# A change to a kernel

A Trainium2 kernel in raw Bass. Each change is traced through the code before it is run; then its result is given, and at the end why.

## The inputs

The reference program's inputs, by name, type and shape:

~~~text
L0_attn_a_x: float32 [8, 512, 128]
L0_attn_a_time_mix_k: float32 [1, 1, 128]
L0_attn_a_time_mix_v: float32 [1, 1, 128]
L0_attn_a_time_mix_r: float32 [1, 1, 128]
L0_attn_a_time_decay: float32 [128]
L0_attn_a_time_first: float32 [128]
L0_attn_a_Wk: float32 [128, 128]
L0_attn_a_Wv: float32 [128, 128]
L0_attn_a_Wr: float32 [128, 128]
L0_attn_a_Wo: float32 [128, 128]
L0_attn_b_Wq: float32 [128, 128]
L0_attn_b_Wk: float32 [128, 128]
L0_attn_b_Wv: float32 [128, 128]
L0_ffn_W1: float32 [8, 128, 512]
L0_ffn_b1: float32 [8, 512]
L0_ffn_W2: float32 [8, 512, 128]
L0_ffn_b2: float32 [8, 128]
L0_ffn_Wr: float32 [128, 8]
L0_ffn_br: float32 [8]
L1_attn_a_wqk: float32 [128, 128]
L1_attn_a_bqk: float32 [128]
L1_attn_a_gamma: float32 [2, 128]
L1_attn_a_beta: float32 [2, 128]
L1_attn_a_wv: float32 [128, 128]
L1_attn_a_bv: float32 [128]
L1_attn_a_rel_bias: float32 [32]
L1_attn_b_in_proj_w: float32 [512, 128]
L1_attn_b_conv_w: float32 [256, 1, 4]
L1_attn_b_conv_b: float32 [256]
L1_attn_b_x_proj_w: float32 [40, 256]
L1_attn_b_dt_proj_w: float32 [256, 8]
L1_attn_b_dt_proj_b: float32 [256]
L1_attn_b_A_log: float32 [256, 16]
L1_attn_b_D: float32 [256]
L1_attn_b_out_proj_w: float32 [128, 256]
L1_ffn_gate: float32 [128, 8]
L1_ffn_W1: float32 [8, 128, 256]
L1_ffn_b1: float32 [8, 256]
L1_ffn_W2: float32 [8, 256, 128]
L1_ffn_b2: float32 [8, 128]
~~~

## The kernel

This version passes the check below. Parts that the changes do not touch are left out, as marked.

~~~python
from contextlib import ExitStack
import math
import concourse.bass as bass
from concourse import mybir
F32 = mybir.dt.float32
F32R = mybir.dt.float32r
ALU = mybir.AluOpType
ACT = mybir.ActivationFunctionType
AX_X = mybir.AxisListType.X
P = 128
BATCHES = 8
S = 512
TILES = S // P
EPS = 1e-5
BIG = 1e30
class Names:
    pass
def count(b, per, n):
    loop, constant = b
    return loop * (2 * per) + (constant * per + n)
def after(b, n):
    return b[0], b[1] + n
def credit(eng, sem, n):
    eng.nop().then_inc(sem, n)
class Steps:
    def __init__(self, eng, sem, per):
        self.eng, self.sem, self.per, self.n = eng, sem, per, 0
    def begin(self, b):
        assert self.n in (0, self.per), (self.n, self.per)
        self.b, self.n = b, 0
    def mark(self, instruction):
        self.n += 1
        instruction.then_inc(self.sem, 1)
    def need(self):
        self.eng.wait_ge(self.sem, count(self.b, self.per, self.n))
    def done(self, instruction):
        self.mark(instruction)
        self.need()
class Beside:
    def __init__(self, steps):
        self.steps = steps
        self.turn = next(steps)
    def until(self, turn):
        while self.turn <= turn:
            self.turn = next(self.steps, BATCHES * S)
def rows(b, tile=0, tiles=TILES):
    loop, constant = b
    return bass.ds(loop * (2 * S) + (constant * S + tile * P), tiles * P)
def by_tile(ap):
    return ap.rearrange("p (t d) -> p t d", t=TILES)
def over_batches(eng, body):
    with eng.Fori(0, BATCHES // 2) as loop:
        for half in range(2):
            body((loop, half))
def rounds(eng, body, roles=3):
    def straight(r):
        body(*[(0, r - n) if 0 <= r - n < BATCHES else None for n in range(roles)])
    before = roles - 1 + (BATCHES - roles + 1) % 2
    for r in range(before):
        straight(r)
    with eng.Fori(0, (BATCHES - before) // 2) as loop:
        for half in range(2):
            body(*[(loop, before + half - n) for n in range(roles)])
    for r in range(BATCHES, BATCHES + roles - 1):
        straight(r)
def take_statistics(dve, nc, m, s, b, stage, steps):
    loop, n = b
    first = loop * (2 * S) + n * S if n < 2 else (loop * 2 + n) % BATCHES * S
    if stage == 0:
        dve.wait_ge(s.x_loaded, 16 * (BATCHES - 1))
    dve.wait_ge(s.normed, count(b, 1, 8 * stage + 1))
    statistics_of(dve, nc, m, s, bass.ds(first, S), n % 2, steps)
def statistics_of(dve, nc, m, s, columns, h, steps):
# ... lines 74 to 77 left out
    even, odd, mv, half = m.bn[:, h, :, 0:3], m.bn[:, h, :, 3:6], m.mean_var[:, h], m.half_stats
    dve.tensor_tensor(half[:, 0, :], even[:, :, 1], odd[:, :, 1], ALU.add)
    dve.tensor_tensor(half[:, 1, :], even[:, :, 1], odd[:, :, 1], ALU.subtract)
    steps.done(dve.tensor_tensor(half[:, 2, :], even[:, :, 2], odd[:, :, 2], ALU.add))
    dve.tensor_scalar(mv[:, :, 0], half[:, 0, :], 0.5, None, ALU.mult)
    dve.scalar_tensor_tensor(half[:, 3, :], half[:, 1, :], 0.25, half[:, 1, :], ALU.mult, ALU.mult)
    steps.done(dve.tensor_scalar(half[:, 4, :], half[:, 2, :], 1.0 / P, EPS, ALU.mult, ALU.add))
# ... lines 85 to 98 left out
def transpose_batch(pe, nc, m, s, b, stage):
    pe.wait_ge(s.normed, count(b, 1, 8 * stage + 3))
    pe.wait_ge(s.xt, count(b, 1, 8 * stage + 1))
    for t in range(TILES):
        last = pe.transpose(m.bank[0][:, t * P:(t + 1) * P], m.xn[:, b[1] % 2, t * P:(t + 1) * P], m.ident[:, :])
    last.then_inc(s.transposed, 1)
def keep_transposed(act, nc, m, s, b, stage):
    act.wait_ge(s.transposed, count(b, 1, 8 * stage + 3))
    act.activation(m.xt[:, b[1] % 2, 1:S + 1], m.bank[0][:, :], ACT.Copy).then_inc(s.xt, 1)
def xt_ready(eng, s, b, stage):
    eng.wait_ge(s.xt, count(b, 1, 8 * stage + 2))
AHEAD = 6
def experts_tensor(pe, nc, m, s, f, stage):
    NB, E = f.blocks, 8
# ... lines 113 to 115 left out
    def first_layer(b, u, e):
        h = b[1] % 2
        if e == 0:
            pe.wait_ge(f.x_low, count(u, 1, 1))
        pe.wait_ge(f.split, 2 * E * f.use + 2 * e + 2)
        for j in range(NB):
            n = e * NB + j
            pe.wait_ge(f.hidden, count(u, E * NB, n + 1))
            out, block = m.bank[2 + n % 4][:, :], slice(j * P, (j + 1) * P)
            pe.matmul(out, f.w_high[:, e, block], f.xh[:, h, :], start=True, stop=False)
            pe.matmul(out, f.w_high[:, e, block], f.xl[:, h, :], start=False, stop=False)
            pe.matmul(out, f.w_low[:, e, block], f.xh[:, h, :], start=False, stop=True).then_inc(f.first, 1)
    def second_layer(b, u, e):
        pe.wait_ge(f.hidden, count(u, E * NB, (e + 1) * NB + 4))
        pe.wait_ge(f.added, count(u, outs, e + 1))
        out = m.bank[6 + (b[1] * outs + e) % 2]
        for t in range(TILES):
            for j in range(NB):
                last = pe.matmul(out[:, t * P:(t + 1) * P], f.hid[:, e % 2, j, t * P:(t + 1) * P],
                                 f.w2[:, (e * NB + j) * P:(e * NB + j + 1) * P], start=j == 0, stop=j == NB - 1)
        last.then_inc(f.out, 1)
    def logits(b, u):
        xt = m.xt[:, b[1] % 2, 1:S + 1]
        xt_ready(pe, s, b, stage)
        if b[1]:
            pe.wait_ge(f.gates_kept, count(u, 1, 0))
        for t in range(TILES):
            last = pe.matmul(m.bank[1][:, t * E:(t + 1) * E], xt[:, t * P:(t + 1) * P], f.wr[:, :], start=True, stop=True)
        last.then_inc(f.logits, 1)
    def second_biases(b, u):
        for t in range(TILES):
            last = pe.transpose(m.bank[1][0:E, t * P:(t + 1) * P], f.gates[:, b[1] % 2, t, :], m.ident[:, :])
        last.then_inc(f.gates_turned, 1)
        pe.wait_ge(f.gates_kept, count(u, 1, 2))
        pe.wait_ge(f.added, count(u, outs, E + 1))
        out = m.bank[6 + (b[1] * outs + E) % 2]
        for t in range(TILES):
            last = pe.matmul(out[:, t * P:(t + 1) * P], m.gates_t[0:E, t * P:(t + 1) * P], f.b2[:, :], start=True, stop=True)
        last.then_inc(f.out, 1)
    def body(new, now):
        v = after(new, BATCHES * f.use) if new else None
        if not now:
            transpose_batch(pe, nc, m, s, new, stage)
# ... lines 159 to 175 left out
def experts_scalar(act, nc, m, s, f, stage):
    NB, E = f.blocks, 8
# ... lines 178 to 181 left out
    def keep(b):
        act.wait_ge(s.transposed, count(b, 1, 8 * stage + 3))
        act.activation(f.xh[:, b[1] % 2, :], m.bank[0][:, :], ACT.Copy).then_inc(f.x_high, 1)
        keep_transposed(act, nc, m, s, b, stage)
    def exponentials(v):
        act.wait_ge(f.shifted, count(v, 1, 1))
        act.activation(m.r_exp[:, :], m.r_d[:, :], ACT.Exp).then_inc(f.exps, 1)
    def body(new, now):
        v = after(new, BATCHES * f.use) if new else None
        if not now:
            keep(new)
# ... lines 193 to 195 left out
        for e in range(E):
# ... lines 197 to 199 left out
            for j in range(NB):
                n = e * NB + j
                act.wait_ge(f.first, count(u, E * NB, n + 1))
                act.activation(f.hid[:, e % 2, j, :], m.bank[2 + n % 4][:, :], f.func,
                               bias=f.b1[:, n:n + 1]).then_inc(f.hidden, 1)
        if new:
            exponentials(v)
# ... lines 207 to 209 left out
def experts_pool(pool, nc, m, s, f, stage):
    normalise(pool, nc, m, s, (0, 1), stage)
    with pool.Fori(0, BATCHES // 2 - 1) as loop:
        for n in range(2, 4):
            normalise(pool, nc, m, s, (loop, n), stage)
def experts_vector(dve, nc, m, s, f, stage):
    E = 8
# ... lines 217 to 221 left out
    def wide(column):
        return column.unsqueeze(2).to_broadcast([P, TILES, E])
    order = m.order[:, :].rearrange("p (t e) -> p t e", e=E)
    def first_largest(source, hot, peak, top):
        steps.done(dve.tensor_tensor(hot, source, wide(peak), ALU.is_equal))
        steps.done(dve.tensor_tensor(hot, hot, order, ALU.mult))
        steps.done(dve.reduce_max(top, hot, AX_X))
        steps.done(dve.tensor_tensor(hot, hot, wide(top), ALU.is_equal))
    def x_rest(b, u):
        h = b[1] % 2
        dve.wait_ge(f.x_high, count(u, 1, 1))
        xt_ready(dve, s, b, stage)
        dve.tensor_tensor(f.xl[:, h, :], m.xt[:, h, 1:S + 1], f.xh[:, h, :].bitcast(F32), ALU.subtract).then_inc(f.x_low, 1)
    def split(e):
        dve.tensor_copy(f.w_high[:, e, :], f.w1[:, e, :]).then_inc(f.split, 1)
        dve.wait_ge(f.split, 2 * E * f.use + 2 * e + 1)
        dve.tensor_tensor(f.w_low[:, e, :], f.w1[:, e, :], f.w_high[:, e, :].bitcast(F32), ALU.subtract).then_inc(f.split, 1)
    def route(b, u):
# ... lines 240 to 259 left out
        else:
# ... lines 261 to 271 left out
            steps.done(dve.reduce_sum(total, ex, AX_X))
            steps.done(dve.tensor_scalar(total, total, 1e-12, None, ALU.max))
            steps.done(dve.reciprocal(total, total))
            dve.tensor_tensor(gates, ex, wide(total), ALU.mult).then_inc(f.gates_made, 1)
# ... lines 276 to 330 left out
def rwkv_scalar(act, nc, m, s, f, stage):
    act.wait_ge(f.decayed, 1)
    def body(new, now, late, done):
# ... lines 334 to 347 left out
        if now:
            act.wait_ge(f.less, count(now, 2, 2))
            act.wait_ge(f.less_pool, count(now, 2, 2))
            act.activation(f.e[:, h, 0, :], f.d[:, 0, :], ACT.Exp, bias=f.decay[:, 1:2]).then_inc(f.exps, 1)
            act.activation(f.e[:, h, 1:4, :], f.d[:, 1:4, :], ACT.Exp).then_inc(f.exps, 1)
        if new:
# ... lines 354 to 426 left out
NHEADS, HD = 16, 8
HALF_HEADS = NHEADS // 2
PAIRS = [(i, j) for i in range(3) for j in range(3)]
ONES = len(PAIRS) * HD
SLOTS = 16
RING = 3 + SLOTS * TILES
TAKE_QK = 4
STACKS = 16 * (2 * len(PAIRS) + 1)
def ring(b, n):
    return count(b, RING, 2 + n), 2 + (b[1] + n) % 2
def score_place(slot, tile, with_qk):
    n = 1 + slot * TILES + tile
    return n + 2 if slot >= TAKE_QK and with_qk else n
def heads_fill(pool, s, f, stage):
    pool.wait_ge(s.normed, BATCHES * stage + 3)
    pool.memset(f.qs[64:P, :, :, :], 0.0).then_inc(f.stack_cleared, 1)
    pool.wait_ge(f.stack_cleared, 1)
    pool.memset(f.ks[64:P, :, :, :], 1.0).then_inc(f.stack_cleared, 1)
    pool.wait_ge(f.stack_cleared, 2)
# ... lines 446 to 449 left out
    def take_qk(new, now):
        transpose_batch(pe, nc, m, s, new, stage)
        xt_ready(pe, s, new, stage)
        for n, w in ((0, f.wq), (1, f.wk)):
            value, bank = ring(now, 17 + n) if now else (n, 2 + n)
            pe.wait_ge(f.ring_read, value + 1)
            pe.matmul(m.bank[bank][:, :], w[:, :], m.xt[:, new[1] % 2, 1:S + 1], start=True, stop=True).then_inc(f.ring_made, 1)
    def take_v(now):
        value, bank = ring(now, 0)
        xt = m.xt[:, now[1] % 2, 1:S + 1]
        pe.wait_ge(f.ring_read, value + 1)
        for t in range(TILES):
            last = pe.matmul(m.bank[bank][:, t * P:(t + 1) * P], xt[:, t * P:(t + 1) * P], f.wv[:, :], start=True, stop=True)
        last.then_inc(f.ring_made, 1)
    def scores(now, head, tile, with_qk):
        value, bank = ring(now, score_place(head, tile, with_qk))
        h = now[1] % 2
        pe.wait_ge(f.ring_read, value + 1)
        pe.matmul(m.bank[bank][:, :], f.qs[:, h, head, tile * P:(tile + 1) * P], f.ks[:, h, head, :],
                  start=True, stop=True).then_inc(f.ring_made, 1)
    def shifted_scores(b, slot, n):
        group, tile, h = slot // 4, slot % 4, b[1] % 2
        pe.wait_ge(f.exps, count(b, 2 * SLOTS, 2 * slot + n + 1))
        for j in (2 * n, 2 * n + 1):
            head = 4 * group + j
            last = pe.matmul(m.bank[4 + j][:, :], f.ks[:, h, head, tile * P:(tile + 1) * P], f.qs[:, h, head, :],
                             start=True, stop=True)
        last.then_inc(f.scored, 1)
    def weighted_sums(b, slot):
        group, tile, h = slot // 4, slot % 4, b[1] % 2
        if tile == 0:
            pe.wait_ge(f.out_kept, count(b, 4, group + 1))
        pe.wait_ge(f.exps, count(b, 2 * SLOTS, 2 * slot + 2 + 2))
        for j in range(4):
            last = pe.matmul(m.bank[1][32 * j:32 * j + 32, :], f.v[:, h, tile, 4 * group + j, :], f.p[:, slot % 2, j, :],
                             start=tile == 0, stop=tile == 3)
        last.then_inc(f.summed, 1)
    def turn_maxima(b, half):
        pe.wait_ge(f.half_maxima, count(b, 2, half + 1))
        for t in range(TILES):
            last = pe.transpose(m.bank[0][0:HALF_HEADS, t * P:(t + 1) * P],
                                f.maxima[:, t, half * HALF_HEADS:(half + 1) * HALF_HEADS], m.ident[:, :])
        last.then_inc(f.maxima_turned, 1)
    def turn_sums(b, group):
        pe.wait_ge(f.out_kept, count(b, 4, group + 1 + 1))
        for t in range(TILES):
            last = pe.transpose(m.bank[0][:, t * P:(t + 1) * P], f.o[:, t * P:(t + 1) * P], m.ident[:, :])
        last.then_inc(f.turned, 1)
# ... lines 498 to 540 left out
    def highs(new, now):
        keep_transposed(act, nc, m, s, new, stage)
        if new[1]:
            for half in range(2):
                act.wait_ge(f.stacked[half], count(new, STACKS, 0))
        for n in range(2):
            value, bank = ring(now, 17 + n) if now else (n, 2 + n)
            act.wait_ge(f.ring_made, value + 1)
            act.activation(f.part[:, n, 0, :], m.bank[bank][:, :], ACT.Copy).then_inc(f.highs, 1)
    def minus_maxima(b, half):
        act.wait_ge(f.maxima_turned, count(b, 2, half + 1))
        if half or b[1]:
            act.wait_ge(f.lowered[1 - half], count(b, 48, 48 * half))
        act.activation(f.less[:, 0, :], m.bank[0][0:HALF_HEADS, :], ACT.Copy, scale=-1.0).then_inc(f.less_highs, 1)
# ... lines 555 to 572 left out
    def keep_sums(b, group):
        act.wait_ge(f.summed, count(b, SLOTS, 2 + 4 * group + 4))
        act.wait_ge(f.turned, count(b, 4, group + 1))
        act.activation(f.o[:, :], m.bank[1][:, :], ACT.Copy).then_inc(f.out_kept, 1)
# ... lines 577 to 581 left out
    def rests(new, now):
        for n in range(2):
            value, bank = ring(now, 17 + n) if now else (n, 2 + n)
            dve.wait_ge(f.highs, count(new, 2, n + 1))
            dve.tensor_tensor(f.rest[:, n, :], m.bank[bank][:, :], f.part[:, n, 0, :], ALU.subtract).then_inc(f.ring_read, 1)
    def keep_v(now):
        value, bank = ring(now, 0)
        dve.wait_ge(f.ring_made, value + 1)
        dve.tensor_copy(f.v[:, now[1] % 2, :, :, 0:HD], m.bank[bank][:, :].rearrange("p (t h d) -> p t h d", t=TILES, h=NHEADS)
                        ).then_inc(f.ring_read, 1)
    def maxima(now, head, with_qk):
        for tile in range(TILES):
            value, bank = ring(now, score_place(head, tile, with_qk))
            dve.wait_ge(f.ring_made, value + 1)
            dve.reduce_max(f.maxima[:, tile, head:head + 1], m.bank[bank][:, :], AX_X).then_inc(f.ring_read, 1)
        if head % HALF_HEADS == HALF_HEADS - 1:
            dve.wait_ge(f.ring_read, value + 1 + 2)
            dve.nop().then_inc(f.half_maxima, 1)
    def rest_of_maxima(b, half):
        dve.wait_ge(f.less_highs, count(b, 2, half + 1))
        dve.scalar_tensor_tensor(f.less_rest[:, :], m.bank[0][0:HALF_HEADS, :], -1.0, f.less[:, 0, :],
                                 ALU.mult, ALU.subtract).then_inc(f.less_rests, 1)
    def add_sums(b, group):
        o = m.bank[0][:, :].rearrange("p (t j c) -> p t j c", t=TILES, j=4)
        x = m.x[:, rows(b)].rearrange("p (t h d) -> p t h d", t=TILES, h=NHEADS)[:, :, 4 * group:4 * group + 4, :]
        dve.wait_ge(f.turned, count(b, 4, group + 1 + 1))
        steps.b, steps.n = b, 2 * group
        steps.done(dve.reciprocal(f.inverse[:, :, :], o[:, :, :, HD]))
        steps.done(dve.tensor_tensor(f.mean[:, :, :, :], o[:, :, :, 0:HD], f.inverse[:, :, :].unsqueeze(3).to_broadcast([P, TILES, 4, HD]),
                                     ALU.mult))
        dve.tensor_tensor(x, f.mean[:, :, :, :], x, ALU.add).then_inc(f.added, 1)
        dve.wait_ge(f.added, count(b, 4, group + 2))
# ... lines 614 to 639 left out
    def less(b, half):
        pool.wait_ge(f.less_rests, count(b, 2, half + 1))
        pool.tensor_tensor(f.less[:, 1, :], f.less_rest[:, :], f.zero[0:HALF_HEADS, :].to_broadcast([HALF_HEADS, S]), ALU.add).then_inc(f.less_middles, 1)
        pool.wait_ge(f.less_middles, count(b, 2, half + 1))
        pool.tensor_tensor(f.less[:, 2, :], f.less_rest[:, :], f.less[:, 1, :], ALU.subtract).then_inc(f.less_parted, 1)
# ... lines 645 to 663 left out
    def stack(b, half):
        h, heads = b[1] % 2, slice(half * HALF_HEADS, (half + 1) * HALF_HEADS)
        free = sp.to_reg(count(b, 2 * SLOTS, SLOTS * (half + 1)))
        sp.wait_ge(f.parted, count(b, 1, 1))
        sp.wait_ge(f.scored, free)
        rows_of = slice(half * HALF_HEADS * HD, (half + 1) * HALF_HEADS * HD)
        for pair, parts in enumerate(PAIRS):
            for n, stacked in ((0, f.qs), (1, f.ks)):
                sp.dma_start(stacked[pair * HD:(pair + 1) * HD, h, heads, :],
                             f.part[rows_of, n, parts[n], :]).then_inc(f.stacked[half], 16)
        sp.dma_start(f.qs[ONES:ONES + 3, h, heads, :], f.nothing[0:3, :].unsqueeze(1).to_broadcast([3, HALF_HEADS, S])).then_inc(f.stacked[half], 16)
    def lower(b, half):
        h, heads = b[1] % 2, slice(half * HALF_HEADS, (half + 1) * HALF_HEADS)
        sp.wait_ge(f.less_parted, count(b, 2, half + 1))
        for part in range(3):
            sp.dma_start(f.qs[ONES + part:ONES + part + 1, h, heads, :], f.less[:, part, :]).then_inc(f.lowered[half], 16)
    def body(new, now, former):
        if former:
            lower(former, 1)
        if new:
            stack(new, 0)
        if now:
            lower(now, 0)
        if new:
            stack(new, 1)
# ... lines 689 to 691 left out
DEVIATION = math.sqrt(0.25 * math.pi)
TINY = 2.0 ** -24
CENTRE = math.sqrt(0.5)
STARTS = [sum(S - i * P for i in range(j)) for j in range(TILES + 1)]
PAIRED = STARTS[TILES]
# ... lines 697 to 729 left out
def laplace_scalar(act, nc, m, s, f, stage):
    steps = Steps(act, f.scalar_steps, 1)
    def body(new, now, late, done):
        if new:
# ... lines 734 to 736 left out
            if new[1]:
                act.wait_ge(f.queries, count(new, 1, 0))
            act.activation(f.sq[:, :], m.bank[2][:, :], ACT.Sigmoid, bias=f.bqk[:, :]).then_inc(f.gates, 1)
            act.wait_ge(f.values_biased, count(new, 1, 1))
            if late:
# ... lines 742 to 757 left out
def laplace_vector(dve, nc, m, s, f, stage):
# ... lines 759 to 762 left out
    def body(new, now, late, done):
# ... lines 764 to 794 left out
        if late:
            dve.wait_ge(f.halves, count(late, 1, 1))
            dve.tensor_scalar(f.p[:, :], g, 0.5, None, ALU.add).then_inc(f.weights, 1)
            dve.wait_ge(f.weights, count(late, 2, 1))
            for j in range(TILES):
# ... lines 800 to 815 left out
HALVES, GROUPS, STATES = 2, 16, 16
NG = HALVES * GROUPS
JUST = P // GROUPS
TAPS = 4
SMALL_EXP = 2.0 ** -7
QUAD = 4
KEPT = 7
def channel_group(i):
    return i % 4 * 4 + i // 4
def mamba_tensor(pe, nc, m, s, f, stage):
    def spread(b, n):
        half, g = divmod(n, GROUPS)
        h = b[1] % 2
        chosen = f.choose[:, channel_group(g), :]
        pe.wait_ge(f.decays, count(b, NG, n + 1))
        pe.matmul(m.bank[2 + n % 2][:, :], chosen, f.high[:, h, 0, half, :], start=True, stop=False)
        pe.matmul(m.bank[2 + n % 2][:, :], chosen, f.low[:, h, 0, half, :], start=False, stop=True).then_inc(f.spread, 1)
        pe.wait_ge(f.driven, count(b, NG, n + 1))
        pe.matmul(m.bank[4 + n % 2][:, :], chosen, f.high[:, h, 1, half, :], start=True, stop=False)
        pe.matmul(m.bank[4 + n % 2][:, :], chosen, f.low[:, h, 1, half, :], start=False, stop=True).then_inc(f.spread, 1)
    def add_states(b, first):
        half, within = first // GROUPS, first % GROUPS // QUAD
        if within == 0:
            pe.wait_ge(f.ended, count(b, HALVES, half + 1))
        pe.wait_ge(f.weighed, count(b, NG, first + QUAD + 8))
        for n in range(first, first + QUAD):
            quarter = n % 4
            last = pe.matmul(m.bank[6 + half][32 * quarter:32 * quarter + 32, :], f.gather[:, within, :], f.hc[:, n % 8, :],
                             start=within == 0, stop=within == 3)
        last.then_inc(f.summed, 1)
    def prepare(b, former):
        h = b[1] % 2
        xt = f.xt[:, h, :]
        yield 0
        if b[1]:
            pe.wait_ge(f.biased, count(b, 2, 0))
        transpose_batch(pe, nc, m, s, b, stage)
        yield 2
        xt_ready(pe, s, b, stage)
        for half in range(HALVES):
            for tap in range(TAPS):
                yield 2 + 2 * half + tap // 2
                last = pe.matmul(m.bank[1 - half][:, :], f.w_tap[:, half, tap, :], xt[:, tap:tap + S], start=tap == 0, stop=tap == TAPS - 1)
            last.then_inc(f.inner, 1)
        yield 7
        if former:
            result(former, b)
        for part in range(HALVES):
            yield 8 + 2 * part
            pe.wait_ge(f.kept, count(b, KEPT, 2))
            if part and former:
                pe.wait_ge(f.added, count(former, 1, 2))
            pe.matmul(m.bank[part][:, :], f.w_in[:, 2 + part, :], xt[:, TAPS - 1:], start=True, stop=True).then_inc(f.inner, 1)
        yield 10
        pe.wait_ge(f.x_made, count(b, 2, 2))
        pe.wait_ge(f.kept, count(b, KEPT, 3))
        for half in range(HALVES):
            last = pe.matmul(m.bank[0][0:JUST, :], f.w_dt[:, half, :], f.x[:, h, half, :], start=half == 0, stop=half == 1)
        last.then_inc(f.projected, 1)
        for n in range(2):
            for half in range(HALVES):
                yield 12 + 2 * n + half
                if half == 0:
                    pe.wait_ge(f.kept, count(b, KEPT, 4 + n))
                last = pe.matmul(m.bank[1 - n][:, :], f.w_bc[:, half, n, :], f.x[:, h, half, :], start=half == 0, stop=half == 1)
            last.then_inc(f.projected, 1)
        for half in range(HALVES):
            yield 16 + half
            pe.wait_ge(f.kept, count(b, KEPT, 6 + half))
            pe.matmul(m.bank[1 - half][:, :], f.w_delta[:, half, :], f.dt[:, :], start=True, stop=True).then_inc(f.delta_made, 1)
    def result(b, new):
        pe.wait_ge(f.gated, count(b, 1, 1))
        pe.wait_ge(f.added, count(b, 1, 1))
        if new:
            pe.wait_ge(f.kept, count(new, KEPT, 2))
        else:
            pe.wait_ge(f.biased, 2 * BATCHES)
        for t in range(TILES):
            for half in range(HALVES):
                last = pe.matmul(m.bank[1][:, t * P:(t + 1) * P], f.y[:, half, t * P:(t + 1) * P], f.w_out[:, half, :],
                                 start=half == 0, stop=half == 1)
        last.then_inc(f.out, 1)
    def body(new, now, former):
        steps = Beside(prepare(new, former)) if new else None
        for n in range(NG):
            if now:
                if n == 0:
                    pe.wait_ge(f.highs, count(now, 2, 2))
                    pe.wait_ge(f.lows, count(now, 2, 2))
                spread(now, n)
            if steps:
                steps.until(n)
            if former and n == 2:
                add_states(former, NG - QUAD)
            if now and n >= 6 and n % QUAD == 2:
                add_states(now, n - 6)
            if former and not new and n == 8:
                result(former, None)
    pe.wait_ge(f.chosen, 1)
    pe.wait_ge(f.taps_folded, 2 * TAPS)
    pe.wait_ge(f.padded, 1)
    rounds(pe, body)
def mamba_scalar(act, nc, m, s, f, stage):
    credit(act, f.decays, 2)
    act.activation(f.rates[:, :], f.rates[:, :], ACT.Exp).then_inc(f.rate_exps, 1)
    act.wait_ge(f.rates_ready, 1)
    steps = Steps(act, f.scalar_steps, 2)
    def prepare(b):
        h = b[1] % 2
        yield 1
        act.wait_ge(s.transposed, count(b, 1, 8 * stage + 3))
        act.activation(f.xt[:, h, TAPS - 1:], m.bank[0][:, :], ACT.Copy).then_inc(s.xt, 1)
        for half in range(HALVES):
            yield 4 + 2 * half
            act.wait_ge(f.inner, count(b, 4, half + 1))
            act.activation(f.x_tanh[:, half, :], m.bank[1 - half][:, :], ACT.Tanh, bias=f.taps[:, half, TAPS:TAPS + 1])
            act.activation(f.conv[:, half, :], m.bank[1 - half][:, :], ACT.Identity, bias=f.taps[:, half, TAPS:TAPS + 1]).then_inc(f.kept, 1)
        for half in range(HALVES):
            yield 9 + 2 * half
            act.wait_ge(f.inner, count(b, 4, half + 3))
            act.activation(f.z_half[:, half, :], m.bank[half][:, :], ACT.Copy, scale=0.5)
            act.activation(f.z_tanh[:, half, :], m.bank[half][:, :], ACT.Tanh, scale=0.5).then_inc(f.kept, 1)
        yield 12
        act.wait_ge(f.projected, count(b, 3, 1))
        act.activation(f.dt[:, :], m.bank[0][0:JUST, :], ACT.Copy).then_inc(f.kept, 1)
        if b[1] >= 2:
            act.wait_ge(f.weighed, count(b, NG, 8 - NG))
            act.wait_ge(f.driven, count(b, NG, 2 - NG))
        for n in range(2):
            yield 14 + 2 * n
            act.wait_ge(f.projected, count(b, 3, n + 2))
            act.activation(f.bc[:, h, n, :], m.bank[1 - n][:, :], ACT.Copy).then_inc(f.kept, 1)
        yield 18
        act.wait_ge(f.biased, count(b, 2, 2))
        steps.begin(b)
        steps.mark(act.activation(f.small[:, :, :], f.v[:, :, :], ACT.Abs))
        yield 19
        steps.need()
        steps.mark(act.activation(f.small[:, :, :], f.small[:, :, :], ACT.Exp, scale=-1.0))
        yield 20
        steps.need()
        act.activation(f.delta[:, :, :], f.small[:, :, :], ACT.Ln, bias=f.one[:, :]).then_inc(f.logs, 1)
        yield 26
        act.wait_ge(f.deltas, count(b, 1, 1))
        act.activation(f.high[:, h, 0, :, :], f.delta[:, :, :], ACT.Copy).then_inc(f.highs, 1)
        yield 28
        act.wait_ge(f.inputs, count(b, 1, 1))
        act.activation(f.high[:, h, 1, :, :], f.du[:, :, :], ACT.Copy).then_inc(f.highs, 1)
    def body(new, now, former):
        beside = Beside(prepare(new)) if new else None
        for n in range(NG):
            if now:
                half, g = divmod(n, GROUPS)
                act.wait_ge(f.spread, count(now, 2 * NG, 2 * n + 1))
                act.wait_ge(f.states, count(now, NG, n + 1))
                col = half * GROUPS + channel_group(g)
                act.activation(f.keep[:, n % 4, :], m.bank[2 + n % 2][:, :], ACT.Exp,
                               scale=f.rates[:, col:col + 1]).then_inc(f.decays, 1)
            if beside:
                beside.until(n)
    rounds(act, body)
def mamba_vector(dve, nc, m, s, f, stage):
    dve.wait_ge(f.rate_exps, 1)
    dve.memset(f.one[:, :], 1.0)
    dve.tensor_scalar(f.taps[:, :, :], f.taps[:, :, :], 0.5, None, ALU.mult).then_inc(f.taps_halved, 1)
    dve.wait_ge(f.raw_loaded, 16)
    dve.tensor_copy(f.choose[:, :, :], f.raw).then_inc(f.chosen, 1)
    dve.tensor_scalar(f.rates[:, :], f.rates[:, :], -1.0, None, ALU.mult).then_inc(f.rates_ready, 1)
    dve.wait_ge(f.taps_halved, 1)
    dve.wait_ge(f.wide_loaded, 16)
    for half in range(HALVES):
        for tap in range(TAPS):
            dve.scalar_tensor_tensor(f.w_tap[:, half, tap, :], f.w_in[:, half, :], 0.5, f.wide_taps[:, half, tap, :], ALU.mult, ALU.mult).then_inc(f.taps_folded, 1)
    dve.wait_ge(f.chosen, 1)
    dve.wait_ge(f.rates_ready, 1)
    credit(dve, f.driven, 2)
    credit(dve, f.states, 4)
    credit(dve, f.ended, 2)
    credit(dve, f.added, 1)
    steps = Steps(dve, f.steps, 3)
    series = Steps(dve, f.series_steps, 4)
    def prepare(b, former):
        h = b[1] % 2
        for half in range(HALVES):
            yield 5 + 2 * half
            dve.wait_ge(f.kept, count(b, KEPT, half + 1))
            dve.scalar_tensor_tensor(f.x[:, h, half, :], f.x_tanh[:, half, :], 1.0, f.conv[:, half, :], ALU.add, ALU.mult).then_inc(f.x_made, 1)
        yield 12
        dve.wait_ge(f.kept, count(b, KEPT, 4))
        dve.scalar_tensor_tensor(f.z[:, h, :, :], f.z_tanh[:, :, :], 1.0, f.z_half[:, :, :], ALU.add, ALU.mult)
        for half in range(HALVES):
            yield 17 + half
            dve.wait_ge(f.delta_made, count(b, 2, half + 1))
            if half == 0:
                dve.wait_ge(f.x_made, count(b, 2, 2))
            dve.tensor_scalar(f.v[:, half, :], m.bank[1 - half][:, :], f.delta_bias[:, half:half + 1], None, ALU.add).then_inc(f.biased, 1)
        e, t = f.small[:, :, :], f.series[:, :, :]
        yield 21
        dve.wait_ge(f.logs, count(b, 1, 1))
        series.begin(b)
        dve.tensor_scalar(f.is_small[:, :, :], e, SMALL_EXP, None, ALU.is_lt)
        series.mark(dve.tensor_scalar(t, e, 1.0 / 3, -0.5, ALU.mult, ALU.add))
        yield 22
        series.need()
        series.mark(dve.tensor_tensor(t, t, e, ALU.mult))
        yield 23
        series.need()
        series.mark(dve.scalar_tensor_tensor(t, t, 1.0, e, ALU.add, ALU.mult))
        yield 24
        series.need()
        yield 25
        series.mark(dve.copy_predicated(f.delta[:, :, :], f.is_small[:, :, :], t))
        series.need()
        dve.scalar_tensor_tensor(f.delta[:, :, :], f.v[:, :, :], 0.0, f.delta[:, :, :], ALU.max, ALU.add).then_inc(f.deltas, 1)
        yield 26
        dve.wait_ge(f.deltas, count(b, 1, 1))
        dve.tensor_tensor(f.du[:, :, :], f.delta[:, :, :], f.x[:, h, :, :], ALU.mult).then_inc(f.inputs, 1)
        for n, whole in ((0, f.delta), (1, f.du)):
            yield 27 + 2 * n
            dve.wait_ge(f.highs, count(b, 2, n + 1))
            dve.tensor_tensor(f.low[:, h, n, :, :], whole[:, :, :], f.high[:, h, n, :, :].bitcast(F32), ALU.subtract).then_inc(f.lows, 1)
    def drive(b, n):
        dve.wait_ge(f.spread, count(b, 2 * NG, 2 * n + 2))
        dve.tensor_tensor(f.drive[:, n % 4, :], m.bank[4 + n % 2][:, :], f.bc[:, b[1] % 2, 0, :], ALU.mult).then_inc(f.driven, 1)
    def scan(b, n):
        dve.wait_ge(f.decays, count(b, NG, n + 1 + 2))
        dve.wait_ge(f.driven, count(b, NG, n + 1 + 2))
        dve.wait_ge(f.weighed, count(b, NG, n + 5))
        dve.tensor_tensor_scan(f.state[:, n % 4, :], f.keep[:, n % 4, :], f.drive[:, n % 4, :], 0.0,
                               ALU.mult, ALU.add).then_inc(f.states, 1)
    def end(b, half):
        dve.wait_ge(f.summed, count(b, NG // QUAD, (half + 1) * GROUPS // QUAD))
        if half == 0 and b[1]:
            dve.wait_ge(f.out, count(b, 1, 0))
        dve.scalar_tensor_tensor(f.y[:, half, :], f.x[:, b[1] % 2, half, :], f.skip[:, half:half + 1], m.bank[6 + half][:, :],
                                 ALU.mult, ALU.add).then_inc(f.ended, 1)
    def body(new, now, former):
        beside = Beside(prepare(new, former)) if new else None
        for n in range(NG):
            if now:
                drive(now, n)
            if former and n == 0:
                scan(former, NG - 1)
            if now and n:
                scan(now, n - 1)
            if former:
                if n == 4:
                    end(former, 1)
                if n == 5:
                    dve.wait_ge(f.ended, count(former, HALVES, 2 + 2))
                    dve.tensor_tensor(f.y[:, :, :], f.y[:, :, :], f.z[:, former[1] % 2, :, :], ALU.mult).then_inc(f.gated, 1)
                if n == 9:
                    dve.wait_ge(f.out, count(former, 1, 1))
                    dve.tensor_tensor(m.x[:, rows(former)], m.bank[1][:, :], m.x[:, rows(former)], ALU.add).then_inc(f.added, 1)
            if beside:
                beside.until(n)
            if now and n == 20:
                end(now, 0)
            if new and n == 12:
                if former:
                    dve.wait_ge(f.added, count(former, 1, 2))
                steps.begin(new)
                take_statistics(dve, nc, m, s, after(new, 1), stage, steps)
    rounds(dve, body)
def mamba_pool(pool, nc, m, s, f, stage):
    credit(pool, f.weighed, 8)
    def body(ahead, new, now, former):
        for n in range(NG):
            if ahead and ahead[1] and n == 20:
                normalise(pool, nc, m, s, ahead, stage)
            if now:
                pool.wait_ge(f.states, count(now, NG, n + 1 + 4))
                if now[1] or n >= 8:
                    pool.wait_ge(f.summed, count(now, NG // QUAD, n // QUAD - 1))
                pool.tensor_tensor(f.hc[:, n % 8, :], f.state[:, n % 4, :], f.bc[:, now[1] % 2, 1, :], ALU.mult).then_inc(f.weighed, 1)
    pool.memset(f.xt[:, :, 0:TAPS - 1], 0.0).then_inc(f.padded, 1)
    rounds(pool, body, 4)
def mamba_sync(sp, nc, a, f):
    sp.dma_start(f.raw, a["choose"]).then_inc(f.raw_loaded, 16)
    sp.dma_start(f.wide_taps, a["wide_taps"].partition_broadcast(P)).then_inc(f.wide_loaded, 16)
RWKV, HEADS, LAPLACE, MAMBA, TOP1, TOP2 = "rwkv heads laplace mamba top1 top2".split()
STAGES = [RWKV, TOP1, HEADS, TOP1, LAPLACE, TOP2, MAMBA, TOP2]
WINDOW = S + P
def laplace_buffers(tmp, f):
    f.q, f.k, f.sq, f.qk = (tmp("lap_" + n, [P, S]) for n in "q k sq qk".split())
    f.v, f.vb, f.sv = (tmp("lap_" + n, [P, 2, S]) for n in "v vb sv".split())
    f.y, f.size, f.sign, f.g, f.inverse = (tmp("lap_" + n, [P, 2, PAIRED]) for n in "y size sign g inverse".split())
    f.p = tmp("lap_p", [P, PAIRED])
def laplace_constants(nc, a, sb, sem, loads, setup, m):
# ... lines 1105 to 1116 left out
    loads += [(f.wqk[:, :], a["wqk"]), (f.wv[:, :], a["wv"]), (f.bqk[:, :], a["bqk"]), (f.gb[:, :], a["gb"]),
              (f.bv[:, :], a["bv"].partition_broadcast(P)), (f.causal[:, :], a["causal"]),
              (buckets[:, :], a["buckets"]), (table[:, :], a["table"])]
    scratch = nc.dram_tensor("bias_rows", (P * WINDOW,), F32)
    half = WINDOW // 2
    def look_up(pe):
        for n in range(2):
            last = pe.matmul(m.bank[6 + n][0:1, 0:half], table[:, :], buckets[:, n * half:(n + 1) * half], start=True, stop=True)
        last.then_inc(f.row, 1)
        pe.wait_ge(f.row_kept, 1)
    def scale(dve):
        dve.wait_ge(f.row, 1)
        for n in range(2):
            last = dve.tensor_scalar(row[:, n * half:(n + 1) * half], m.bank[6 + n][0:1, 0:half],
                                     math.sqrt(P) / DEVIATION, -CENTRE / DEVIATION, ALU.mult, ALU.add)
        last.then_inc(f.row_kept, 1)
    def skew(sp):
        sp.wait_ge(f.row_kept, 1)
        sp.dma_start(bass.AP(tensor=scratch, offset=0, ap=[[WINDOW, P], [1, WINDOW]]), row[0:1, :].unsqueeze(1).to_broadcast([1, P, WINDOW])).then_inc(f.rows_stored, 16)
        sp.wait_ge(f.rows_stored, 16)
        sp.dma_start(f.toeplitz[:, :], bass.AP(tensor=scratch, offset=P - 1, ap=[[WINDOW - 1, P], [1, S]])).then_inc(f.skewed, 16)
    setup.late_tensor.append(look_up)
    setup.late_vector.append(scale)
    setup.late_sync.append(skew)
    return f
def rwkv_memory(nc, a, sb, tmp, sem, loads, setup, m):
    f = Names()
    f.weights_mixed, f.decayed, f.kvr, f.mixed, f.added, f.out = (
        sem("rwkv_" + n) for n in "weights_mixed decayed kvr mixed added out".split())
    f.less, f.less_pool, f.exps, f.below, f.logs, f.inverses, f.steps = (
        sem("rwkv_" + n) for n in "less less_pool exps below logs inverses steps".split())
    f.maxima, f.tops, f.sums, f.scaled, f.decay_exp, f.mixes, f.prepared = (
        sem("rwkv_" + n) for n in "maxima tops sums scaled decay_exp mixes prepared".split())
    f.terms, f.ahead_steps, f.k_kept, f.vr_kept = (sem("rwkv_" + n) for n in "terms ahead_steps k_kept vr_kept".split())
    f.w_now, f.w_before, f.wo = sb("w_now", [P, 3, P]), sb("w_before", [P, 3, P]), sb("wo", [P, P])
    f.mix, f.unmix, f.decay, f.first = sb("mix", [P, 3]), sb("unmix", [P, 3]), sb("decay", [P, 2]), sb("first", [P, 1])
    f.k, f.vr = tmp("rwkv_k", [P, 2, S]), tmp("rwkv_vr", [P, 2, 2, S])
    f.largest, f.sum_w, f.sum_wv = (tmp(n, [P, 2, S + 1]) for n in ("largest", "sum_w", "sum_wv"))
    f.top, f.ev, f.num, f.den, f.log, f.inverse, f.rw = (tmp("rwkv_" + n, [P, S]) for n in "top ev num den log inverse rw".split())
    f.d, f.e, f.ew = tmp("less", [P, 4, S]), tmp("exps", [P, 2, 4, S]), tmp("rwkv_ew", [P, 2, S])
    loads += [(f.w_now[:, :, :], a["wkvr"]), (f.wo[:, :], a["wo"]), (f.mix[:, :], a["mix"]), (f.decay[:, 0:1], a["decay"]),
              (f.first[:, :], a["first"])]
    def decay_scalar(act):
        act.activation(f.decay[:, 1:2], f.decay[:, 0:1], ACT.Exp).then_inc(f.decay_exp, 1)
    def mix_vector(dve):
        dve.wait_ge(f.decay_exp, 1)
        dve.tensor_scalar(f.decay[:, 1:2], f.decay[:, 1:2], -1.0, None, ALU.mult).then_inc(f.decayed, 1)
        dve.tensor_scalar(f.unmix[:, :], f.mix[:, :], -1.0, 1.0, ALU.mult, ALU.add).then_inc(f.mixes, 1)
        dve.wait_ge(f.mixes, 1)
        for n in range(3):
            dve.tensor_scalar(f.w_before[:, n, :], f.w_now[:, n, :], f.unmix[:, n:n + 1], None, ALU.mult).then_inc(f.weights_mixed, 1)
        dve.wait_ge(f.weights_mixed, 3)
        for n in range(3):
            dve.tensor_scalar(f.w_now[:, n, :], f.w_now[:, n, :], f.mix[:, n:n + 1], None, ALU.mult).then_inc(f.weights_mixed, 1)
        dve.memset(f.largest[:, :, 0:1], -BIG)
        dve.memset(f.sum_w[:, :, 0:1], 0.0)
        dve.memset(f.sum_wv[:, :, 0:1], 0.0).then_inc(f.prepared, 1)
        dve.wait_ge(f.prepared, 1)
        dve.wait_ge(f.decayed, 1)
    setup.scalar.append(decay_scalar)
    setup.vector.append(mix_vector)
    return f
def mamba_memory(nc, a, sb, tmp, sem, loads):
    f = Names()
    f.decays, f.spread, f.driven, f.weighed, f.summed, f.inner, f.x_made = (
        sem("mamba_" + n) for n in "decays spread driven weighed summed inner x_made".split())
    f.kept, f.projected, f.ended, f.delta_made, f.highs, f.lows, f.gated = (
        sem("mamba_" + n) for n in "kept projected ended delta_made highs lows gated".split())
    f.added, f.out, f.chosen, f.rates_ready, f.scalar_steps, f.biased, f.logs = (
        sem("mamba_" + n) for n in "added out chosen rates_ready scalar_steps biased logs".split())
    f.deltas, f.inputs, f.states, f.steps, f.series_steps, f.rate_exps, f.raw_loaded = (
        sem("mamba_" + n) for n in "deltas inputs states steps series_steps rate_exps raw_loaded".split())
    f.wide_loaded, f.taps_halved, f.taps_folded, f.padded = (
        sem("mamba_" + n) for n in "wide_loaded taps_halved taps_folded padded".split())
    f.w_in, f.w_dt, f.w_bc = sb("w_in", [P, 4, P]), sb("w_dt", [P, HALVES, JUST]), sb("w_bc", [P, HALVES, 2, P])
    f.w_delta, f.w_out = sb("w_delta", [JUST, HALVES, P]), sb("w_out", [P, HALVES, P])
    f.taps, f.delta_bias, f.skip = sb("taps", [P, HALVES, TAPS + 1]), sb("delta_bias", [P, HALVES]), sb("skip", [P, HALVES])
    f.rates, f.one, f.gather = sb("rates", [P, NG]), sb("one", [P, 1]), sb("gather", [P, 4, 32])
    f.choose, f.w_tap = tmp("choose", [P, GROUPS, P], F32R), tmp("w_tap", [P, HALVES, TAPS, P])
    f.xt = tmp("m_xt", [P, 2, TAPS - 1 + S])
    f.x, f.z = (tmp("m_" + n, [P, 2, HALVES, S]) for n in "xz")
    f.conv, f.x_tanh, f.z_half, f.z_tanh, f.y = (tmp("m_" + n, [P, HALVES, S]) for n in "conv x_tanh z_half z_tanh y".split())
    f.v, f.small, f.delta, f.series, f.du = f.conv, f.x_tanh, f.z_half, f.z_tanh, f.z_tanh
    f.is_small = tmp("is_small", [P, HALVES, S], mybir.dt.uint32)
    f.high, f.low = tmp("high", [P, 2, 2, HALVES, S], F32R), tmp("low", [P, 2, 2, HALVES, S], F32R)
    f.dt, f.bc = tmp("dt", [JUST, S]), tmp("bc", [P, 2, 2, S])
    f.keep, f.drive, f.state = (tmp("m_" + n, [P, 4, S]) for n in "keep drive state".split())
    f.hc = tmp("m_hc", [P, 2 * QUAD, S])
    f.raw = f.keep[:, :, :].rearrange("p a (b c) -> p (a b) c", c=P)
    f.wide_taps = f.conv[:, :, :].rearrange("p h (t c) -> p h t c", t=TAPS)
    loads += [(f.w_in[:, :, :], a["w_in"]), (f.w_dt[:, :, :], a["w_dt"]), (f.w_bc[:, :, :, :], a["w_bc"]),
              (f.w_delta[:, :, :], a["w_delta"]), (f.w_out[:, :, :], a["w_out"]), (f.taps[:, :, :], a["taps"]),
              (f.delta_bias[:, :], a["delta_bias"]), (f.skip[:, :], a["skip"]), (f.rates[:, :], a["a_log"]),
              (f.gather[:, :, :], a["gather"])]
    return f
def heads_weights(a, sb, sem, loads):
    f = Names()
    f.scored, f.summed, f.turned, f.ring_read, f.ring_made, f.exps, f.out_kept = (
        sem("heads_" + n) for n in "scored summed turned ring_read ring_made exps out_kept".split())
    f.half_maxima, f.maxima_turned, f.highs, f.less_highs, f.steps, f.ahead_steps, f.less_rests = (
        sem("heads_" + n) for n in "half_maxima maxima_turned highs less_highs steps ahead_steps less_rests".split())
    f.added, f.middles, f.parted, f.less_middles, f.less_parted, f.stacked0, f.stacked1 = (
        sem("heads_" + n) for n in "added middles parted less_middles less_parted stacked0 stacked1".split())
    f.lowered0, f.lowered1, f.cleared, f.stack_cleared = (
        sem("heads_" + n) for n in "lowered0 lowered1 cleared stack_cleared".split())
    f.stacked, f.lowered = (f.stacked0, f.stacked1), (f.lowered0, f.lowered1)
    f.zeroed = sem("heads_zeroed")
    f.wq, f.wk, f.wv = (sb("h_w" + n, [P, P]) for n in "qkv")
    loads += [(f.wq[:, :], a["h_wq"]), (f.wk[:, :], a["h_wk"]), (f.wv[:, :], a["h_wv"])]
    return f
def heads_buffers(tmp, f):
    BF16 = mybir.dt.bfloat16
    f.part, f.rest = tmp("part", [P, 2, 3, S], BF16), tmp("rest", [P, 2, S])
    f.less, f.less_rest = tmp("h_less", [HALF_HEADS, 3, S], BF16), tmp("less_rest", [HALF_HEADS, S])
    f.p, f.o = tmp("h_p", [P, 2, 4, S]), tmp("h_o", [P, S])
    f.maxima, f.inverse, f.mean = tmp("maxima", [P, TILES, NHEADS]), tmp("h_inverse", [P, TILES, 4]), tmp("h_mean", [P, TILES, 4, HD])
    f.zero = tmp("zero", [P, 1])
    f.nothing = tmp("nothing", [4, S], BF16)
    f.v = tmp("h_v", [P, 2, TILES, NHEADS, 32])
    f.qs, f.ks = (tmp(n, [P, 2, NHEADS, S], BF16) for n in ("qs", "ks"))
def build(nc, a, out, stages):
    ctx = ExitStack()
    with ctx:
        def sem(name):
            return ctx.enter_context(nc.semaphore(name))
        def into(stack):
            return lambda name, shape, dtype=F32: stack.enter_context(nc.sbuf_tensor(name, shape, dtype))
        sb = into(ctx)
        m = Names()
        m.banks = ctx.enter_context(nc.psum_tensor("banks", [P, 8, 512], F32))
        m.bank = [m.banks[:, i, :] for i in range(8)]
        m.x = sb("x", [P, BATCHES * S])
        m.ident = sb("ident", [P, P])
        m.minus_half = sb("minus_half", [P, TILES])
        m.bn = sb("bn", [P, 2, TILES, 6])
        m.mean_var = sb("mean_var", [P, 2, TILES, 2])
        m.half_stats = sb("half_stats", [P, 5, TILES])
        m.rstd = sb("rstd", [P, 2, TILES])
        m.xn = sb("xn", [P, 2, S])
        m.xt = sb("xt", [P, 2, S + 1])
        m.order = sb("order", [P, TILES * 8])
        m.r_l, m.r_d, m.r_exp, m.r_hot, m.r_two = (sb(n, [P, TILES * 8]) for n in ("r_l", "r_d", "r_exp", "r_hot", "r_two"))
        m.r_col = sb("r_col", [P, 3, TILES])
        m.gates = sb("gates", [P, 2, TILES, 8])
        m.gates_t = sb("gates_t", [8, S])
        s = Names()
        s.first_loaded, s.x_loaded = sem("s_first_loaded"), sem("s_x_loaded")
        s.loaded, s.filled, s.stats, s.rstd, s.centred, s.normed, s.transposed = (
            sem("s_" + n) for n in "loaded filled stats rstd centred normed transposed".split())
# ... lines 1266 to 1271 left out
        loads.append((m.order[:, :], a["order"]))
        plans = [None] * len(stages)
        setup = Names()
        setup.vector, setup.scalar, setup.late_tensor, setup.late_vector, setup.late_sync = [], [], [], [], []
# ... lines 1276 to 1345 left out
        def between(eng, n):
            eng.drain().then_inc(s.stage, 1)
            eng.wait_ge(s.stage, 4 * (n + 1))
        late = max([n + 1 for n, kind in enumerate(stages) if kind in (RWKV, TOP1, HEADS)], default=0)
        filling = stages.index(HEADS) - 1 if HEADS in stages else None
        all_loaded = 1 if stages[0] == RWKV and len(stages) > 1 else 0
        def arrived(eng, kind, n):
            if n == all_loaded:
                eng.wait_ge(s.loaded, 16 * len(loads))
            if kind in (TOP2, MAMBA) and late_loads:
                eng.wait_ge(s.late, 16 * len(late_loads))
# ... lines 1357 to 1389 left out
        def _(pe):
            pe.wait_ge(s.first_loaded, 16 * len(first_loads))
            credit(pe, s.transposed, 2)
            for n, (f, tensor, _, _, _) in enumerate(plans):
                arrived(pe, stages[n], n)
                if n == all_loaded:
                    for do in setup.late_tensor:
                        do(pe)
                tensor(pe, nc, m, s, f, n)
                between(pe, n)
        @block.scalar
        def _(act):
            act.wait_ge(s.first_loaded, 16 * len(first_loads))
            act.wait_ge(s.filled, 1)
            credit(act, s.xt, 1)
            for do in setup.scalar:
                do(act)
            for n, (f, _, scalar, _, _) in enumerate(plans):
                arrived(act, stages[n], n)
                scalar(act, nc, m, s, f, n)
                between(act, n)
# ... lines 1411 to 1443 left out
def lay_out(i, np):
    def f(v):
        return np.ascontiguousarray(np.asarray(v))
    d = {"x": f(i["L0_attn_a_x"]), "ident": np.eye(P, dtype=np.float32)}
    d["order"] = f(np.tile(np.arange(8, 0, -1, dtype=np.float32), (P, TILES)))
# ... lines 1449 to 1455 left out
    d["bv"] = f(np.tile(np.asarray(i["L1_attn_a_bv"]), TILES))
    key, query = np.arange(P)[:, None], np.arange(P)[None]
    d["causal"] = f(np.where(query >= key, np.float32(1), np.float32(0)))
    n = np.maximum(np.arange(WINDOW) - (P - 1), 0)
    large = 16 + (np.log(np.maximum(n, 1).astype(np.float32) / 16) / math.log(128 / 16) * 16).astype(np.int32)
    bucket = np.where(n < 16, n, np.minimum(large, 31))
    d["buckets"] = f((np.arange(32)[:, None] == bucket[None]).astype(np.float32))
    d["wkvr"] = f(np.stack([np.asarray(i["L0_attn_a_" + w]).T for w in ("Wk", "Wv", "Wr")], 1))
    d["wo"] = f(np.asarray(i["L0_attn_a_Wo"]).T)
# ... lines 1465 to 1471 left out
    d["w_bc"] = f(np.tile(by_half[:, :, JUST:].reshape(P, HALVES, 2, 1, STATES), (1, 1, 1, JUST, 1)).reshape(P, HALVES, 2, P))
    d["w_delta"] = f(w["dt_proj_w"].T.reshape(JUST, HALVES, P))
    d["w_out"] = f(w["out_proj_w"].T.reshape(HALVES, P, P).transpose(1, 0, 2))
    d["taps"] = f(np.concatenate([w["conv_w"][:, 0], w["conv_b"][:, None]], 1).reshape(HALVES, P, TAPS + 1).transpose(1, 0, 2))
    d["wide_taps"] = f(w["conv_w"][:, 0].reshape(HALVES, P, TAPS).transpose(0, 2, 1))
    d["delta_bias"], d["skip"] = f(w["dt_proj_b"].reshape(HALVES, P).T), f(w["D"].reshape(HALVES, P).T)
    d["a_log"] = f(w["A_log"].reshape(HALVES * GROUPS, JUST * STATES).T)
    part, channel = np.arange(P), np.arange(P)
    d["choose"] = f((channel[:, None, None] == np.arange(GROUPS)[None, :, None] * JUST + part // STATES).astype(np.float32))
    d["gather"] = f((np.arange(32)[None, None] == np.arange(4)[None, :, None] * JUST + (part // STATES)[:, None, None]).astype(np.float32))
    for n in "qkv":
        w = np.asarray(i["L0_attn_b_W" + n]).T
# ... lines 1484 to 1486 left out
    d["t1br"] = f(np.tile(np.asarray(i["L0_ffn_br"]), TILES))
    return d
def kernel(**inputs):
    import numpy as np
    import concourse.bacc as bacc
    from concourse.bass_utils import run_bass_kernel_spmd
    nc = bacc.Bacc("TRN2", target_bir_lowering=False, num_devices=1)
    arrays = {f"in_{k}": v for k, v in lay_out(inputs, np).items()}
    aps = {k[3:]: nc.dram_tensor(k, v.shape, mybir.dt.from_np(v.dtype), kind="ExternalInput").ap() for k, v in arrays.items()}
    out = nc.dram_tensor("out_x", (BATCHES, S, P), F32, kind="ExternalOutput").ap()
    build(nc, aps, out, STAGES)
    r = run_bass_kernel_spmd(nc, [arrays], core_ids=[0])
    return r.results[0]["out_x"]
~~~

## The check

Each version is built for the chip and then run in the instruction-level simulator with its race detector on. The run must end, and the outputs must be finite and agree with the reference within bounds. A version can fail by a data race, a semaphore race, a deadlock, NaN or inf, wrong values, a read of memory that it has not written, or a refusal by the build. The simulator fills memory that was never written with NaN and refuses most reads of bytes that still belong to an earlier tile. The race detector takes semaphore waits and drains, with what follows from them, as order. Queue order serves between TensorE's matmuls and transposes, except in the row-tile case below; on another engine it does not order a compute instruction's write after an earlier compute instruction's read, whatever the distance. It also counts as data races, when nothing orders them, two engines on one PSUM bank and 32-partition quadrant, reads included; two matmuls from different row tiles of one tiling mode into one bank and quadrant; and two Pool instructions in which different Q7 cores both read or both write the same 16 partitions, the cores being counted from each operand's start partition. A wait on an engine's compute instruction covers its earlier compute instructions. Most reads of SBUF or PSUM bytes last written under another tensor's name are refused, padding included.

## Change 1, to the kernel above

~~~diff
--- before.py
+++ after.py
@@ -945,7 +945,12 @@
             yield 14 + 2 * n
             act.wait_ge(f.projected, count(b, 3, n + 2))
             act.activation(f.bc[:, h, n, :], m.bank[1 - n][:, :], ACT.Copy).then_inc(f.kept, 1)
-        yield 18
+        for half in range(HALVES):
+            yield 17 + half
+            act.wait_ge(f.delta_made, count(b, 2, half + 1))
+            if half == 0:
+                act.wait_ge(f.x_made, count(b, 2, 2))
+            act.activation(f.v[:, half, :], m.bank[1 - half][:, :], ACT.Identity, bias=f.delta_bias[:, half:half + 1]).then_inc(f.biased, 1)
         act.wait_ge(f.biased, count(b, 2, 2))
         steps.begin(b)
         steps.mark(act.activation(f.small[:, :, :], f.v[:, :, :], ACT.Abs))
@@ -1003,12 +1008,6 @@
         yield 12
         dve.wait_ge(f.kept, count(b, KEPT, 4))
         dve.scalar_tensor_tensor(f.z[:, h, :, :], f.z_tanh[:, :, :], 1.0, f.z_half[:, :, :], ALU.add, ALU.mult)
-        for half in range(HALVES):
-            yield 17 + half
-            dve.wait_ge(f.delta_made, count(b, 2, half + 1))
-            if half == 0:
-                dve.wait_ge(f.x_made, count(b, 2, 2))
-            dve.tensor_scalar(f.v[:, half, :], m.bank[1 - half][:, :], f.delta_bias[:, half:half + 1], None, ALU.add).then_inc(f.biased, 1)
         e, t = f.small[:, :, :], f.series[:, :, :]
         yield 21
         dve.wait_ge(f.logs, count(b, 1, 1))
~~~

### Trace

1. Hunks.
 - Hunk 1, `mamba_scalar.prepare`: `yield 18` is replaced by a loop at turns 17 and 18. It waits on `f.delta_made` and `f.x_made`, reads `m.bank[1]` then `m.bank[0]` plus `f.delta_bias`, writes `f.v` (alias of `f.conv`) and increments `f.biased`.
 - Hunk 2, `mamba_vector.prepare`: the matching loop goes. The DVE loses its waits on `f.delta_made` and `f.x_made`, and its two increments of `f.biased`.

2. Operands of the new activation. The input is an fp32 PSUM bank, the output is fp32 SBUF, and the bias is a [128,1] SBUF column. The Trainium skill's ScalarE page gives scale and bias as immediates or per-partition pointers, and ScalarE can read PSUM. `f.delta_bias` is in `late_loads`, which `arrived` waits for. No legality problem appears.

3. Counts and progress. For batch 0 the ACT turns run 14, 16, 17, 18, 18, 19, 20. PE at turn 16 needs `kept` 6, and at turn 17 `kept` 7; ACT supplies these at turns 14 and 16, before its first `delta_made` wait. `x_made` 2 comes from DVE turns 5 and 7, which need only `kept` 1 and 2. `f.biased` still rises by 2 per batch, reaching 16 at the end, as `pe.wait_ge(f.biased, 2 * BATCHES)` requires. Only ACT increments it now, so there is no mixing of incrementers. No cycle is visible.

4. Banks. Does PE overwrite bank 0 or 1 under the new reads? The next batch's PE work starts with `pe.wait_ge(f.biased, count(b, 2, 0))` when `b[1]` is non-zero. In the last round `result` waits for 16. Half 0 reads bank 1 while PE writes bank 0 for half 1, so the banks differ. Those waits close it.

5. `f.v`, written over `f.conv`. The DVE reads `f.conv` to make `f.x`; ACT waits `x_made` 2 before writing, which orders write after read. The DVE later reads `f.v` at turn 25, after `f.logs`, and Ln is an ACT instruction later than both `biased` ones. RAW is ordered.

6. The lost DVE wait on `x_made`. `f.du` reads `f.x` at turn 26. `logs` was incremented by ACT after ACT's own `x_made` wait, so that order follows transitively.

7. The lost DVE increments. What did they cover? At DVE turn 12 stands `dve.scalar_tensor_tensor(f.z[:, h, :, :], f.z_tanh[:, :, :], 1.0, f.z_half[:, :, :], ...)`, with no increment of its own. The old `biased` instructions followed it on the DVE, so ACT's wait on `f.biased` covered its reads. The aliases are `f.delta = f.z_half` and `f.series = f.du = f.z_tanh`.
 - `f.series` is written by the DVE at turn 21. In between, at n == 12 after `until(12)`, `take_statistics` runs `steps.done(...)`, a DVE wait on a later DVE instruction. That covers the z instruction, so this write is ordered.
 - `f.delta` is written by ACT at turn 20: `act.activation(f.delta[:, :, :], f.small[:, :, :], ACT.Ln, ...)`. Its order after the DVE read of `z_half` needs a new path.

8. Middle trip, `now` present. At n=20 ACT executes `act.wait_ge(f.states, count(now, NG, n + 1))`, value 21 with 4 credits, so scans 0 to 16 are done. Scan 16 is issued at DVE n=17, after the z instruction at n=12. That wait covers the read, so steady rounds are ordered.

9. First trip. `rounds` calls `straight(0)` with `new=(0, 0)`, `now=None`, `former=None`. ACT then skips the `f.spread` and `f.states` waits. The ACT waits up to Ln are:
 - `s.transposed`, `inner`, `projected` and `delta_made` from PE;
 - `x_made` 2 from DVE turns 5 and 7, which precede z at turn 12;
 - `biased` and `scalar_steps`, incremented by ACT itself.
 
 Does PE carry the missing order? For batch 0 its waits after turn 7 are `kept` values from ACT and `x_made` 2; with `now` absent `spread` is not run. The statistics increments come after z, but no printed wait in this ACT round uses them. Elided lines of `statistics_of` cannot add a wait to the ACT path, which is printed.

 So in round 0 the DVE read of all of `z_half` needs only `kept` 4, while ACT may proceed through dt, bc, v, Abs, Exp and Ln without any signal that this read ended. ACT's Ln writes the same bytes. Distance in time supplies no edge.

10. Last trips. Batch 7 is prepared with `now` set, so the `states` wait holds there as in step 8.

11. Weighing. Counts, banks, operands and the moved `f.v` hold. The removed `biased` increment was also the only release of `z_half` in round 0, where `states` is not waited for. The unordered pair, DVE read against ACT write, exists on every schedule of batch 0, and a detector that accepts only waits and drains should report it. Forecast: a data race.

Verdict before the run: it fails with a data race (chance of passing: 5 in 100).

### Result

The version failed with a data race.

~~~text
RaceCondition: Single-core race (core 0)
WRITE(m_z_half) without proper synchronization with prior op READ(m_z_half) which is DVE instruction #2673, but this WRITE is only synchronized with DVE instructions through #2672.
Prior Instruction I-16019 : DVE TensorScalarPtr wait:S[mamba_kept]>=4 out=[dt.float32@m_z_set:[[2048, 128], [1, 1024]]] in=[dt.float32@m_z_tanh_set:[[1024, 128], [1, 1024]], 1, dt.float32@m_z_half_set:[[1024, 128], [1, 1024]]] op0=AluOpType.add reverse0=False op1=AluOpType.mult reverse1=False apply_transpose=False is_tensor_scalar_addr=False is_scalar_tensor_tensor=True is_tensor_tensor_scan=False negate_second_output=False 
Current Instruction I-10860 : ACT Activation wait:S[mamba_scalar_steps]>=2 out=[dt.float32@m_z_half_set:[[1024, 128], [1, 1024]]] in=[dt.float32@m_x_tanh_set:[[1024, 128], [1, 1024]], dt.float32@one_set:[[1, 128], [1, 1]], 1, 0] func=ActivationFunctionType.Ln  update:S[mamba_logs]++1
~~~

## Trying a fix

Step 9 found it: WRITE(m_z_half) is ACT's Ln in round 0, and READ(m_z_half), DVE instruction #2673 behind mamba_kept>=4, is the z instruction. Synchronization reaching #2672 stops short. z must increment f.x_made, making three per batch; ACT waits for three.

~~~diff
--- before.py
+++ after.py
@@ -868,5 +868,5 @@
             pe.matmul(m.bank[part][:, :], f.w_in[:, 2 + part, :], xt[:, TAPS - 1:], start=True, stop=True).then_inc(f.inner, 1)
         yield 10
-        pe.wait_ge(f.x_made, count(b, 2, 2))
+        pe.wait_ge(f.x_made, count(b, 3, 2))
         pe.wait_ge(f.kept, count(b, KEPT, 3))
         for half in range(HALVES):
@@ -950,5 +950,5 @@
             act.wait_ge(f.delta_made, count(b, 2, half + 1))
             if half == 0:
-                act.wait_ge(f.x_made, count(b, 2, 2))
+                act.wait_ge(f.x_made, count(b, 3, 3))
             act.activation(f.v[:, half, :], m.bank[1 - half][:, :], ACT.Identity, bias=f.delta_bias[:, half:half + 1]).then_inc(f.biased, 1)
         act.wait_ge(f.biased, count(b, 2, 2))
@@ -1008,5 +1008,5 @@
         yield 12
         dve.wait_ge(f.kept, count(b, KEPT, 4))
-        dve.scalar_tensor_tensor(f.z[:, h, :, :], f.z_tanh[:, :, :], 1.0, f.z_half[:, :, :], ALU.add, ALU.mult)
+        dve.scalar_tensor_tensor(f.z[:, h, :, :], f.z_tanh[:, :, :], 1.0, f.z_half[:, :, :], ALU.add, ALU.mult).then_inc(f.x_made, 1)
         e, t = f.small[:, :, :], f.series[:, :, :]
         yield 21
~~~

ACT's wait for the third f.x_made increment now covers the z read before Ln. PE still waits for the two x increments, at 3 per batch. The z instruction needs only kept 4, which ACT supplies before turn 17, so no cycle appears. The uncounted third increment follows the counted two on the DVE. The remaining risks are a miscounted wait and a second hidden hazard; neither shows in the printed Mamba code. Chance of passing: 91 in 100.

The patched version passed the check.

The pass confirms that completion of the z read now releases Ln; it does not prove each hunk alone, and the patched version was not run on a chip. The fault is cured. In round 0 the `f.v` activations at turn 17 now also wait for z, which they need not; in later rounds the `states` wait at n=17 covers z already. A wait for the third increment just before Ln would do. "The z instruction needs only kept 4" fits round 0; later, waits such as `f.spread` and `f.out` also stand ahead of it on the DVE.

## Why change 1 failed

The deciding rule is the check's: a wait on an engine's compute instruction covers its earlier compute instructions. Before the change, ACT's `act.wait_ge(f.biased, count(b, 2, 2))` waited on DVE instructions that stood behind the unmarked z instruction, so it covered that read. The Trainium skill's overview agrees that engines run in parallel and that unsynchronised access to the same memory is a real hazard. A chip has no order here either; whether Ln overtakes the read in time is not run.

The trace in hindsight. The forecast was right. Steps 7 to 9 decided it, and they hold: the lost release of `z_half`, the `states` wait that orders later rounds, and round 0 without it. Recounted: `kept` 4 for batch 0 is 7·0 + 4; `f.biased` ends at 16; at n=20 `states` 21 less 4 credits is 17 scans, 0 to 16, the last issued at DVE n=17, after z at 12. The patched version keeps the moved loop and passes, which settles steps 3 to 6 for the check. Step 7 leaned on `take_statistics`, whose `steps.done` is printed in `statistics_of`, and step 9 set the left-out lines of that function aside because the ACT path is printed.

To carry over. When an incrementing instruction moves to another engine, list the earlier reads and writes on its old engine that its increment also released, follow their buffers through aliases, and test each kind of round, such as a first one in which waits for other roles are skipped.
